# A change to a kernel

A Trainium2 kernel in raw Bass. Each change is traced through the code before it is run; then its result is given, and at the end why.

## The inputs

From the reference program:

~~~python
kernel_name = 'mk_xattn_ffn_d2_seqx_r4_8ca3ec'
~~~

The reference program's inputs, by name, type and shape:

~~~text
x: float32 [64, 128, 256]
ctx_1024: float32 [64, 128, 256]
L0_xattn_Wq: float32 [256, 256]
L0_xattn_bq: float32 [256]
L0_xattn_Wk: float32 [256, 256]
L0_xattn_bk: float32 [256]
L0_xattn_Wv: float32 [256, 256]
L0_xattn_bv: float32 [256]
L0_xattn_Wo: float32 [256, 256]
L0_xattn_bo: float32 [256]
L0_ffn_ln1_w: float32 [256]
L0_ffn_ln1_b: float32 [256]
L0_ffn_ln2_w: float32 [256]
L0_ffn_ln2_b: float32 [256]
L0_ffn_smha_sim: float32 [256, 8]
L0_ffn_smha_gates: float32 [8]
L0_ffn_q_proj: float32 [8, 256, 128]
L0_ffn_k_proj: float32 [8, 256, 128]
L0_ffn_v_proj: float32 [8, 256, 128]
L0_ffn_o_proj: float32 [8, 128, 256]
L0_ffn_moe_sim: float32 [256, 8]
L0_ffn_moe_gates: float32 [8]
L0_ffn_w1: float32 [8, 256, 256]
L0_ffn_w2: float32 [8, 256, 256]
L1_xattn_Wq: float32 [256, 256]
L1_xattn_bq: float32 [256]
L1_xattn_Wk: float32 [256, 256]
L1_xattn_bk: float32 [256]
L1_xattn_Wv: float32 [256, 256]
L1_xattn_bv: float32 [256]
L1_xattn_Wo: float32 [256, 256]
L1_xattn_bo: float32 [256]
L1_ffn_router_w: float32 [8, 256]
L1_ffn_router_b: float32 [8]
L1_ffn_expert_w: float32 [8, 256, 256]
L1_ffn_expert_b: float32 [8, 256]
~~~

## The kernel

This version passes the check below. Parts that the changes do not touch are left out, as marked.

~~~python
from collections import namedtuple
from contextlib import ExitStack
import numpy as np
import concourse.bass as bass
from concourse import mybir
F32 = mybir.dt.float32
F32R = mybir.dt.float32r
BF16 = mybir.dt.bfloat16
U32 = mybir.dt.uint32
I32 = mybir.dt.int32
ALU = mybir.AluOpType
ACT = mybir.ActivationFunctionType
AX = mybir.AxisListType
P = 128
C = 256
KT = C // P
H = 16
D = C // H
E = 8
HID = 128
UH = 4
UNITS = H // UH
LN_EPS = 1e-5
HIDDEN = 1e30
CHUNK = 8
ROW = C + 4
N_SEQ = 64
LARGEST = 3e38
class Named:
    pass
def named(**values):
    return namedtuple("named", values)(*values.values())
def wait(eng, sem, value):
    if isinstance(value, int) and value <= 0:
        return
    eng.wait_ge(sem, value)
def is_(index, value):
    return isinstance(index, int) and index == value
def mm3(pe, out, left, right, first, last):
    pe.matmul(out, left[0], right[0], start=first, stop=False)
    pe.matmul(out, left[1], right[0], start=False, stop=False)
    return pe.matmul(out, left[0], right[1], start=False, stop=last)
class Signals:
    def __init__(self, nc, before=None):
        self.nc, self.before = nc, before
        self.stack, self.all = ExitStack(), []
    def sem(self, name):
        self.all.append(self.stack.enter_context(self.nc.semaphore(name)))
        return self.all[-1]
    def clear_before(self, sp):
        if self.before is not None:
            for sem in self.before.all:
                sp.sem_clear(sem)
# ... lines 54 to 69 stand in the diff
            bits = np.array([rest], np.float32).view(np.uint32) & np.uint32(0xFFFF0000)
            out.append(np.float64(bits.view(np.float32)[0]))
            rest = rest - out[-1]
        return out
    count_q, count_k = np.zeros((P, P)), np.zeros((P, P))
    for j in range(UNITS):
        half, quarter = k % 2 == j // 2, k % 4 == j
        more = 1.5 if j % 2 == j // 2 else 2.0
        for r, (mine, times) in enumerate(((half, 2.0), (quarter, more))):
# ... lines 79 to 96 stand in the diff
        "token": np.arange(N_SEQ)[None, :] * P + k[:, None],
        "tiles": np.tile(np.arange(N_SEQ + E), (P, 1)),
        "rank": np.tile(np.arange(E, 0, -1), (P, 2, 1)),
        "minus_half": np.full((P, 2), -0.5),
        "one": np.ones((P, 1)),
        "euler": np.full((P, 2, E), np.e),
    }
ROWS = [("L0_ffn_smha_gates", E), ("L0_ffn_moe_gates", E), ("L1_ffn_router_b", E)] + [
    (f"{L}_xattn_{n}", C) for L in ("L0", "L1") for n in ("bv", "bo")] + [
    (f"L0_ffn_{n}", C) for n in ("ln1_w", "ln1_b", "ln2_w", "ln2_b")]
FIRST_ROWS = 3 * E + 2 * C
COLUMNS = [(f"{L}_xattn_{n}", 1) for L in ("L0", "L1") for n in ("bq", "bk")] + [
    ("L0_ffn_smha_sim", E), ("L0_ffn_moe_sim", E), ("L1_ffn_router_w", E)]
def layouts(a):
    on_partitions = lambda w: w.reshape(KT, P, -1).transpose(1, 0, 2).reshape(P, -1)
    def score_order(w):
        return w.reshape(-1, UNITS, 2, 2, D).transpose(0, 2, 1, 3, 4).reshape(w.shape)
    def value_order(w):
        return w.reshape(-1, 2, 2, UH, D).transpose(0, 2, 1, 3, 4).reshape(w.shape)
    def output_order(w):
        return w.reshape(KT, 2, UH, D, C).transpose(0, 2, 1, 3, 4).reshape(C, C)
    def attention_weights(wq, wk, wv, wo):
        return np.concatenate([on_partitions(w) for w in (score_order(wq), score_order(wk), value_order(wv),
                                                          output_order(wo))], 1)
    a = dict(a)
    for L in ("L0", "L1"):
        for n in ("bq", "bk"):
            a[f"{L}_xattn_{n}"] = score_order(a[f"{L}_xattn_{n}"])
        a[f"{L}_xattn_bv"] = value_order(a[f"{L}_xattn_bv"])
    n_seq = a["ctx_1024"].shape[0]
    ctx = a["ctx_1024"].reshape(n_seq // 2, 2, P, KT, P).transpose(0, 4, 3, 1, 2).reshape(n_seq // 2, P, KT * 2 * P)
    L0, L1 = ([a[f"{L}_xattn_{n}"] for n in ("Wq", "Wk", "Wv", "Wo")] for L in ("L0", "L1"))
    qkv = np.concatenate([a[f"L0_ffn_{n}_proj"] for n in "qkv"], 2)
    columns = {**a, "L1_ffn_router_w": a["L1_ffn_router_w"].T}
    expert_b = a["L1_ffn_expert_b"].reshape(E * C)
    return {
        "x": a["x"], "ctx": ctx,
        "constants": np.concatenate([c.reshape(P, -1).astype(np.float32) for c in constants().values()], 1),
        "rows": np.concatenate([a[n] for n, _ in ROWS]),
        "columns": np.concatenate([on_partitions(columns[n]) for n, _ in COLUMNS], 1),
        "expert_b": expert_b,
        "weights0": attention_weights(*(w.T for w in L0)),
        "weights1": np.concatenate([on_partitions(w) for w in qkv] + [w for w in a["L0_ffn_o_proj"]], 1),
        "weights2": np.concatenate([on_partitions(w) for n in ("w1", "w2") for w in a[f"L0_ffn_{n}"]], 1),
        "weights3": attention_weights(*L1),
        "weights4": np.concatenate([on_partitions(w.T) for w in a["L1_ffn_expert_w"]], 1),
    }
def busy(pe, S, bank, count):
    for _ in range(count):
        pe.matmul(S.bank[bank], S.before16, S.before16.unsqueeze(1).broadcast_to([P, 4, P]), start=True, stop=True)
class Norm:
    def __init__(self, dve, step):
        self.dve, self.step, self.done = dve, step, 0
    def then(self, ins):
        self.done += 1
        ins.then_inc(self.step, 1)
        self.dve.wait_ge(self.step, self.done)
MEAN_STEPS, VAR_STEPS, SECOND_STEPS = 4, 7, 12
def mean_steps(chain, S, at):
# ... lines 156 to 181 left out
GROUP = 4
# ... lines 183 to 189 left out
    xT_ps = [S.bank[n].rearrange("p (k t) -> p k t", k=KT) for n in (0, 1)]
    dotsT_ps = [S.bank[n][0:E, 0:2 * P] for n in (6, 3)]
    dots_ps = [S.bank[n][:, 0:2 * GROUP * E].rearrange("p (s e) -> p s e", s=2 * GROUP) for n in (2, 7)]
    return xT_ps, dotsT_ps, dots_ps, S.bank[2][:, 0:E]
def sum_columns(pe, S, R, X):
    pe.wait_ge(X.ones_ready, 1)
    for k in range(KT):
        last = pe.matmul(route_banks(S)[3], X.ones[:], R.raw[:, k, :], start=k == 0, stop=k == KT - 1)
    last.then_inc(X.sums_made, 1)
def turn_x(pe, S, X, p):
    wait(pe, X.xT_kept, p - 1)
    for k in range(KT):
        for s in range(2):
            last = pe.transpose(route_banks(S)[0][p % 2][:, k, s * P:(s + 1) * P], S.x[:, 2 * p + s, k * P:(k + 1) * P],
                                S.ident[:])
    last.then_inc(X.xT_made, 1)
def dot_router(pe, S, R, X, p):
    pe.wait_ge(X.xT_kept, p + 1)
    wait(pe, X.dotsT_kept, p - 1)
    for k in range(KT):
        last = pe.matmul(route_banks(S)[1][p % 2], R.raw[:, k, :], X.xT[:, p % 2, k, :], start=k == 0, stop=k == KT - 1)
    last.then_inc(X.dotsT_made, 1)
def turn_dots(pe, S, X, p):
    pe.wait_ge(X.dotsT_kept, p + 1)
    if p < GROUP:
        pe.wait_ge(X.sums_kept, 1)
    for s in range(2):
        last = pe.transpose(route_banks(S)[2][p // GROUP % 2][:, 2 * (p % GROUP) + s, :],
                            X.dotsT[:, p % 2, s * P:(s + 1) * P], S.ident[0:E, 0:E])
    last.then_inc(X.dots_made, 1)
def keep_x(act, S, X, p):
    act.wait_ge(X.xT_made, p + 1)
    wait(act, X.dotsT_made, p - 1)
    act.activation(X.xT[:, p % 2], route_banks(S)[0][p % 2], ACT.Copy).then_inc(X.xT_kept, 1)
def keep_dots(act, S, X, p):
    act.wait_ge(X.dotsT_made, p + 1)
    wait(act, X.dots_made, p - 1)
    act.activation(X.dotsT[:, p % 2], route_banks(S)[1][p % 2], ACT.Copy).then_inc(X.dotsT_kept, 1)
def keep_sums(dve, S, X):
    dve.wait_ge(X.sums_made, 1)
    dve.tensor_copy(X.column_sums[:], route_banks(S)[3]).then_inc(X.sums_kept, 1)
    dve.wait_ge(X.sums_kept, 1)
def describe(dve, S, X, at):
    dve.scalar_tensor_tensor(S.rows[:, at, C], S.mean[:, at], -1.0, S.rstd[:, at], ALU.mult, ALU.mult).then_inc(X.meta, 1)
    dve.tensor_copy(S.rows[:, at, C + 1], S.rstd[:, at]).then_inc(X.meta, 1)
    dve.tensor_copy(S.rows[:, at, C + 3].bitcast(U32), S.token[:, at]).then_inc(X.meta, 1)
def offsets(dve, S, R, X, g):
    size = [P, 2 * GROUP, E]
    shift = S.rows[:, 2 * GROUP * g:2 * GROUP * (g + 1), C].unsqueeze(2).broadcast_to(size)
    over = lambda t: t.unsqueeze(1).broadcast_to(size)
    dve.wait_ge(X.meta, 3 if g < S.n_seq // (2 * GROUP) - 1 else 6)
    dve.tensor_tensor(X.offset[:], over(X.column_sums[:]), shift, ALU.mult).then_inc(X.offset_step, 1)
    dve.wait_ge(X.offset_step, 2 * g + 1)
    dve.tensor_tensor(X.offset[:], X.offset[:], over(R.bias[:]), ALU.add).then_inc(X.offset_step, 1)
    dve.wait_ge(X.offset_step, 2 * g + 2)
def attention(nc, S, L, ctx_dram, W, bias, counted, load_next, signals, first, next_norms, next_table, x_dram=None, R=None, X=None):
    NP = S.n_seq // 2
    early, late = slice(0, S.n_seq - 4), slice(S.n_seq - 2, S.n_seq)
# ... lines 248 to 254 stand in the diff
        sem = lambda name: signals.sem(f"{L}_{name}")
        normed = sb("normed", [P, 2, C])
        ctx_in = sb("ctx_in", [P, 2, KT * 2 * P])
        nT = [sb("nT_hi", [P, KT, 2 * P], F32R), sb("nT_lo", [P, KT, 2 * P], F32R)]
        cT = [sb("cT_hi", [P, 2, KT, 2 * P], F32R), sb("cT_lo", [P, 2, KT, 2 * P], F32R)]
        q_sb = sb("q", [P, KT, 2 * P])
        q_half = sb("q_half", [P, 2, KT, 2 * P])
        kT = sb("kT", [P, 2, KT, 2 * P])
        v_pad = sb("v_pad", [P, 2, 2, 2, 2 * UH, 32])
        probs = sb("probs", [P, UNITS, UH, P])
        probsT = sb("probsT", [P, UNITS, UH, P])
        neg_max = sb("neg_max", [P, UNITS, UH])
        sums, recip = sb("sums", [P, 2, KT, UH, 2]), sb("recip", [P, 2, KT, UH * 2])
        recip_wide = sb("recip_wide", [P, 2, KT, UH * 2 * D])
        o_raw, o_sb = sb("o_raw", [P, 2, 2, KT * P]), sb("o", [P, KT * P])
        oT = [sb("oT_hi", [P, 2, KT, P], F32R), sb("oT_lo", [P, 2, KT, P], F32R)]
        score_bank = [S.bank[u].rearrange("p (h k) -> p h k", h=UH) for u in range(UNITS)]
        pT_ps = [S.bank[n].rearrange("p (h k) -> p h k", h=UH) for n in (4, 0, 4, 4)]
        o_ps = S.bank[5].rearrange("p (z m q) -> p z m q", z=2, m=KT)
        nT_ps, k_ps = (S.bank[6].rearrange("p (k t) -> p k t", k=KT) for _ in range(2))
        v_ps = S.bank[6].rearrange("p (s c) -> p s c", s=2)
        q_ps = S.bank[7].rearrange("p (k t) -> p k t", k=KT)
        y_ps = S.bank[7].rearrange("p (s c) -> p s c", s=2)
        ctx_loaded = [sem("ctx_even_loaded"), sem("ctx_odd_loaded")]
        n_ready, bo_added, x_done = sem("n_ready"), sem("bo_added"), sem("x_done")
        tn_ready, nhi_ready, nlo_ready = sem("tn_ready"), sem("nhi_ready"), sem("nlo_ready")
        chi_ready, clo_ready = sem("chi_ready"), sem("clo_ready")
        q_made, k_made, v_made, y_made = sem("q_made"), sem("k_made"), sem("v_made"), sem("y_made")
        q_ready, kT_ready, v_ready, v_cleared = sem("q_ready"), sem("kT_ready"), sem("v_ready"), sem("v_cleared")
        halves_ready = sem("halves_ready")
        scores_ready, max_ready, exp_done = sem("scores_ready"), sem("max_ready"), sem("exp_done")
        pT_made, pT_ready, pv_done, o_kept = sem("pT_made"), sem("pT_ready"), sem("pv_done"), sem("o_kept")
        recip_done, recip_spread, recip_turned = sem("recip_done"), sem("recip_spread"), sem("recip_turned")
        o_done, o_ready, stats_done = sem("o_done"), sem("o_ready"), sem("stats_done")
        whi_ready, wlo_ready = sem("whi_ready"), sem("wlo_ready")
        late_step, late_root, late_ready = sem("late_step"), sem("late_root"), sem("late_ready")
        next_step, next_root = sem("next_step"), sem("next_root")
        pieces = attention_pieces(S, W)
        BY_ORDER = (1, 2, 0, 3)
        more = lambda p, ahead: not any(is_(p, NP - 1 - d) for d in range(ahead))
        def pairs(eng, step, unrolled=False):
            if unrolled:
                for p in range(NP):
                    step(p, p % 2)
                return
            for p in range(HEAD):
                step(p, p % 2)
            if NP > HEAD + 4:
                with eng.Fori(HEAD // 2, NP // 2 - 2) as i:
                    for b in range(2):
                        step(2 * i + b, b)
            for p in range(NP - 4, NP):
                step(p, p % 2)
        with nc.Block() as block:
            @block.sync
            def _(sp):
                def load(p, b):
                    wait(sp, clo_ready, p - 1)
# ... lines 313 to 321 left out
                    load_x(sp, S, x_dram, 4)
                    load_x(sp, S, x_dram, 5)
                    load(3, 1)
                    load_x(sp, S, x_dram, 6)
                    load_x(sp, S, x_dram, 7)
                    S.load_rows(sp)
                wait(sp, wlo_ready, len(pieces))
                next_loaded = load_next(sp)
                if NP > 4:
                    with sp.Fori(2 if first else 1, NP // 2 - 1) as i:
                        for b in range(2):
                            load(2 * i + b, b)
                for b in range(2):
                    load(NP - 2 + b, b)
                if first:
                    sp.wait_ge(S.rows_loaded, 16)
                wait(sp, *next_loaded)
            @block.tensor
            def _(pe):
                def turn_n(p):
                    wait(pe, n_ready, p + 1)
                    wait(pe, v_ready, p)
                    for k in range(KT):
                        for s in range(2):
                            last = pe.transpose(nT_ps[:, k, s * P:(s + 1) * P],
                                                normed[:, s, k * P:(k + 1) * P], S.ident[:])
                    last.then_inc(tn_ready, 1)
                def project_k(p, b):
                    pe.wait_ge(clo_ready, p + 1)
                    pe.wait_ge(nlo_ready, p + 1)
                    for m in range(KT):
                        for k in range(KT):
                            last = mm3(pe, k_ps[:, m, :], [w[:, 1, k, m * P:(m + 1) * P] for w in (W.hi, W.lo)],
                                       [t[:, b, k, :] for t in cT], k == 0, k == KT - 1)
                    last.then_inc(k_made, 1)
                def project_v(p, b):
                    pe.wait_ge(kT_ready, p + 1)
                    for s in range(2):
                        for k in range(KT):
                            last = mm3(pe, v_ps[:, s, :], [t[:, b, k, s * P:(s + 1) * P] for t in cT],
                                       [w[:, 2, k, :] for w in (W.hi, W.lo)], k == 0, k == KT - 1)
                    last.then_inc(v_made, 1)
                def project_q(p, m):
                    if m == 0:
                        pe.wait_ge(nlo_ready, p + 1)
                        wait(pe, x_done, p - 2)
                    for k in range(KT):
                        last = mm3(pe, q_ps[:, m, :], [w[:, 0, k, m * P:(m + 1) * P] for w in (W.hi, W.lo)],
                                   [t[:, k, :] for t in nT], k == 0, k == KT - 1)
                    last.then_inc(q_made, 1)
                def project_o(p, s):
                    if s == 0:
                        pe.wait_ge(o_ready, 2 * p + 2)
                        if is_(p, NP - 1) or is_(p, NP - 2):
                            pe.wait_ge(x_done, p)
                        else:
                            pe.wait_ge(q_ready, p + 3)
                    for k in range(KT):
                        last = mm3(pe, y_ps[:, s, :], [t[:, s, k, :] for t in oT],
# ... lines 381 to 395 stand in the diff
                    for i in range(UH):
                        m, e = divmod(i, 2)
                        for u in range(UNITS):
                            at = slice(32 * u, 32 * u + 32)
                            last = pe.matmul(score_bank[u][:, i, :], q_half[at, e, m, s * P:(s + 1) * P],
                                             kT[at, b, m, s * P:(s + 1) * P], start=False, stop=True,
                                             skip_group_check=True)
                    last.then_inc(scores_ready, 1)
                def turn_p(p, k):
                    wait(pe, exp_done, UP * p + k + 1)
                    if k % UNITS != 1:
                        wait(pe, pT_ready, UP * p + k - (k % UNITS == 2))
                    for i in range(UH):
                        last = pe.transpose(pT_ps[k % UNITS][:, i, :], probs[:, k % UNITS, i, :], S.ident[:])
                    last.then_inc(pT_made, 1)
                def times_v(p, b, k):
                    s, u = divmod(k, UNITS)
                    m, e = divmod(u, 2)
                    wait(pe, pT_ready, UP * p + k + 1)
                    if u == 0:
                        wait(pe, o_kept, 2 * p + s)
                    if k == 0:
                        pe.wait_ge(v_ready, p + 1)
                    for i in range(UH):
                        last = pe.matmul(o_ps[32 * i:32 * (i + 1), 0, m, :], v_pad[:, b, s, e, UH * m + i, :],
                                         probsT[:, u, i, :], start=u == 0, stop=True, skip_group_check=True)
                    last.then_inc(pv_done, 1)
                def turn_recip(p, s):
                    pe.wait_ge(recip_spread, 2 * p + s + 1)
                    for m in range(KT):
                        last = pe.transpose(o_ps[:, 1, m, :], recip_wide[:, s, m, :], S.ident[:])
                    last.then_inc(recip_turned, 1)
                def step(p, b):
                    for s in range(2):
                        before = (p, b, UNITS) if s else (p - 1, 1 - b, UP)
                        exists = s == 1 or not is_(p, 0)
                        score(p, b, s)
                        if exists:
                            turn_p(before[0], before[2] - 1)
                        if s == 0 and more(p, 1):
                            project_v(p + 1, 1 - b)
                        if s == 1 and more(p, 2):
                            project_k(p + 2, b)
                        if exists:
                            for u in range(UNITS, 0, -1):
                                times_v(before[0], before[1], before[2] - u)
                        turn_p(p, UNITS * s)
                        if exists:
                            turn_recip(before[0], before[2] // UNITS - 1)
                        for half in range(2):
                            if s == 0 and more(p, 1):
                                project_q(p + 1, half)
                            if s == 1 and not is_(p, 0):
                                project_o(p - 1, half)
                        turn_p(p, UNITS * s + 1)
                        turn_p(p, UNITS * s + 2)
                        if s == 0 and more(p, 2):
                            turn_n(p + 2)
                turn_n(0)
# ... lines 455 to 464 left out
                pairs(pe, step)
                turn_p(NP - 1, UP - 1)
# ... lines 467 to 469 left out
                for u in range(UNITS, 0, -1):
                    times_v(NP - 1, 1, UP - u)
# ... lines 472 to 489 left out
            def _(act):
# ... lines 491 to 518 left out
                def exps(p, k):
                    s, u = divmod(k, UNITS)
                    act.wait_ge(max_ready, UP * p + k + 1)
                    wait(act, pT_made, UP * p + k - UNITS + 1)
                    if u == 0:
                        wait(act, recip_done, 2 * p + s - 1)
                    for i in range(UH):
                        last = act.activation(probs[:, k % UNITS, i, :], score_bank[u][:, i, :], ACT.Exp,
                                              bias=neg_max[:, u, i:i + 1], scale=-1.0,
                                              accum_out=sums[:, s, u // 2, i, u % 2:u % 2 + 1])
                    last.then_inc(exp_done, 1)
# ... lines 530 to 567 left out
                pairs(act, step, True)
# ... lines 569 to 584 left out
            def _(dve):
# ... lines 586 to 588 left out
                def keep_v(p, b):
                    dve.wait_ge(v_made, p + 1)
                    wait(dve, pv_done, UP * (p - 1))
                    for e in range(2):
                        half = slice(e * P, (e + 1) * P)
# ... lines 594 to 599 left out
                def row_max(p, k):
                    dve.wait_ge(scores_ready, 2 * p + k // UNITS + 1)
                    u = k % UNITS
                    dve.tensor_reduce(neg_max[:, u, :], score_bank[u], AX.X, ALU.min).then_inc(max_ready, 1)
                def keep_p(p, k):
                    dve.wait_ge(pT_made, UP * p + k + 1)
                    wait(dve, pv_done, UP * p + k - UNITS + 1)
                    dve.tensor_copy(probsT[:, k % UNITS], pT_ps[k % UNITS]).then_inc(pT_ready, 1)
                def invert(p, s):
                    dve.wait_ge(exp_done, UP * p + (s + 1) * UNITS)
                    wait(dve, recip_spread, 2 * p + s - 1)
                    dve.reciprocal(recip[:, s], sums[:, s].rearrange("p m h e -> p m (h e)")).then_inc(recip_done, 1)
                def keep_o(p, s):
                    n = 2 * p + s
                    dve.wait_ge(pv_done, UP * p + (s + 1) * UNITS)
# ... lines 615 to 628 left out
                def step(p, b):
                    for s in range(2):
                        before = (p, 0) if s else (p - 1, 1)
                        exists = s == 1 or not is_(p, 0)
                        row_max(p, UNITS * s)
                        if exists:
                            keep_p(before[0], UNITS * before[1] + UNITS - 1)
# ... lines 636 to 638 left out
                        if exists:
                            keep_o(*before)
# ... lines 641 to 706 left out
                pairs(dve, step, True)
                chain = Norm(dve, next_step)
                keep_p(NP - 1, UP - 1)
# ... lines 710 to 734 left out
            def _(pool):
# ... lines 736 to 739 left out
                def split_q(p):
# ... lines 741 to 743 left out
                    for e in range(2):
                        last = pool.tensor_tensor(q_half[:, e].rearrange("p k t -> p (k t)"), flat,
                                                  S.head_half[:, e:e + 1].broadcast_to([P, KT * 2 * P]), ALU.mult)
# ... lines 747 to 753 left out
                def spread(p, s):
                    pool.wait_ge(recip_done, 2 * p + s + 1)
                    wait(pool, recip_turned, 2 * p + s - 1)
                    narrow = recip[:, s].rearrange("p m g -> p (m g)").unsqueeze(2).broadcast_to([P, KT * 2 * UH, D])
                    pool.tensor_tensor(recip_wide[:, s].rearrange("p m (g d) -> p (m g) d", d=D), narrow,
                                       S.one.unsqueeze(2).broadcast_to([P, KT * 2 * UH, D]), ALU.mult).then_inc(recip_spread, 1)
# ... lines 760 to 784 left out
                def root(at, n):
                    pool.wait_ge(late_step, VAR_STEPS * n)
                    pool.tensor_tensor(S.rstd[:, at], S.var[:, at], S.minus_half[:, 0:1].broadcast_to([P, at.stop - at.start]),
# ... lines 788 to 795 left out
                pairs(pool, step, True)
# ... lines 797 to 801 left out
def normalize_gate(dve, chain, G):
# ... lines 803 to 805 left out
    then(dve.tensor_tensor(G.sim[:], G.sim[:], G.norm[:].unsqueeze(1).broadcast_to([P, KT, E]), ALU.mult))
# ... lines 807 to 858 left out
def gate_after(dve, T, out, exp_done, step, index, ready):
# ... lines 860 to 866 left out
    dve.wait_ge(exp_done, index + 1)
# ... lines 868 to 873 left out
def parities(eng, count, step, ahead=2, begin=0, unrolled=False):
    if unrolled:
        for n in range(begin, count):
            step(n, n % 2)
        return
    for n in range(begin, ahead):
# ... lines 880 to 886 left out
def mixture_attention(nc, S, L, W, G, ln_w, ln_b, next_ln, hs_dram, load_next, signals):
    NS = S.n_seq
    late, early = slice(NS - 4, NS), slice(0, NS - 2)
    Q3 = 3 * HID
    ORDER = (3, 0, 1, 2, 5, 4, 7, 6)
    with ExitStack() as mem:
# ... lines 893 to 919 left out
        names = ("n_made scaled n_ready squared guarded rooted tn_ready nhi_ready nlo_ready first_made first_read "
                 "gate_step gate_exp gate_ready kept q_even_made q_odd_made even_added odd_read odd_added "
                 "turned qkT_ready scored max_ready exp_done recip_done pT_made pT_ready attn_made "
# ... lines 923 to 936 left out
        has = lambda s, ahead: not any(is_(s, NS - 1 - d) for d in range(ahead))
        with nc.Block() as block:
# ... lines 939 to 961 left out
            def _(pe):
# ... lines 963 to 995 left out
                def turn_p(s):
                    pe.wait_ge(M.exp_done, s + 1)
                    wait(pe, M.pT_ready, s)
                    pe.transpose(pT_ps, probs[:], S.ident[:]).then_inc(M.pT_made, 1)
                def times_v(s, b):
                    pe.wait_ge(M.pT_ready, s + 1)
# ... lines 1002 to 1056 left out
            def _(act):
# ... lines 1058 to 1093 left out
                def exps(s):
# ... lines 1095 to 1097 left out
                    act.activation(probs[:], masked[:], ACT.Exp, bias=neg_max[:], scale=-1.0, accum_out=row_sum[:]).then_inc(M.exp_done, 1)
                def keep_p(s):
                    act.wait_ge(M.pT_made, s + 1)
                    wait(act, M.attn_made, s)
                    act.activation(probsT[:], pT_ps, ACT.Copy).then_inc(M.pT_ready, 1)
# ... lines 1103 to 1185 left out
            def _(dve):
# ... lines 1187 to 1193 left out
                def gate_first(s):
                    dve.wait_ge(M.first_made, s + 1)
                    dve.wait_ge(M.rooted, s + 1)
                    gate_before(S, dve, T, G, dots_ps.unsqueeze(1), M.gate_step, s)
# ... lines 1198 to 1214 left out
                def row_max(s):
                    dve.wait_ge(M.scored, s + 1)
                    wait(dve, M.exp_done, s)
                    dve.memset(S.carrier[:, 0:1], 0.0)
                    dve.tensor_tensor_reduce(masked[:], scores, S.hidden[:], 1.0, LARGEST, ALU.add, ALU.min, neg_max[:]
                                             ).then_inc(M.max_ready, 1)
                def sum_scale(s):
                    dve.wait_ge(M.exp_done, s + 1)
# ... lines 1223 to 1290 left out
                def affine_next():
                    w, b = (t[:].unsqueeze(1).broadcast_to([P, 2, C]) for t in next_ln)
# ... lines 1293 to 1350 left out
            def _(pool):
# ... lines 1352 to 1383 left out
                def step(s, b):
# ... lines 1385 to 1399 left out
                    halves = S.minus_half[:, 0:1].broadcast_to([P, 4])
# ... lines 1401 to 1426 left out
def mixture_mlp(nc, S, L, W, G, ln_w, ln_b, hs_dram, load_next, signals):
    NS = S.n_seq
    NP = NS // 2
    late = slice(NS - 2, NS)
    early = slice(0, NS - 2)
    with ExitStack() as mem:
# ... lines 1433 to 1464 left out
        has = lambda p, ahead: not any(is_(p, NP - 1 - d) for d in range(ahead))
        with nc.Block() as block:
            @block.sync
            def _(sp):
# ... lines 1469 to 1479 left out
                parities(sp, NP, step, 4, begin=4)
                wait(sp, *next_loaded)
            @block.tensor
            def _(pe):
# ... lines 1484 to 1504 left out
                def up(p, b, e):
# ... lines 1506 to 1523 left out
                def step(p, b):
                    for e in range(E):
# ... lines 1526 to 1529 left out
                        up(p, b, e)
# ... lines 1531 to 1710 left out
            def _(pool):
# ... lines 1712 to 1718 left out
                def affine(p):
                    pool.wait_ge(M.n_made, p)
                    wide = lambda t: t[:].unsqueeze(1).broadcast_to([P, 2, C])
# ... lines 1722 to 1743 left out
def routed_experts(nc, S, L, W, R, X, bias_dram, out_dram, signals):
    NP = S.n_seq // 2
    early, late = slice(0, S.n_seq - 4), slice(S.n_seq - 4, S.n_seq)
# ... lines 1747 to 1754 left out
    with ExitStack() as mem:
# ... lines 1756 to 1785 left out
        names = ("set bias_loaded bias_rounded bias_split whi_ready wlo_ready shifted logit_step gate_step logits_ready exp_done "
# ... lines 1787 to 1792 left out
        with nc.Block() as block:
# ... lines 1794 to 1815 left out
            def _(pe):
                def places(g):
# ... lines 1818 to 1820 left out
                    pe.matmul(flat(place_ps[g % 2]), S.before16, flat(chosen[:, g]), start=True, stop=True)
                    for s in range(GS - 1):
                        rest = GS - 1 - s
                        last = pe.matmul(place_ps[g % 2][:, s + 1:, :], X.ones16[:],
                                         chosen[:, g, s, :].unsqueeze(1).broadcast_to([P, rest, E]),
                                         start=False, stop=True, skip_group_check=True)
                    if g:
                        pe.wait_ge(M.so_far_ready, g)
                        last = pe.matmul(place_ps[g % 2], X.ones16[:],
                                         so_far16[:, g - 1, :].unsqueeze(1).broadcast_to([P, GS, E]),
                                         start=False, stop=True, skip_group_check=True)
# ... lines 1832 to 1880 left out
            def _(act):
# ... lines 1882 to 1884 left out
                for p in range(GROUP, NP):
# ... lines 1886 to 1888 left out
                    if p == GROUP + 1 or p > 2 * GROUP and p % GROUP == 2:
                        act.wait_ge(M.logits_ready, p // GROUP)
                        act.activation(exp[:], logit[:], ACT.Exp).then_inc(M.exp_done, 1)
# ... lines 1892 to 1894 left out
                act.activation(exp[:], logit[:], ACT.Exp).then_inc(M.exp_done, 1)
# ... lines 1896 to 1916 left out
            def _(dve):
                tt = dve.tensor_tensor
                wide = lambda t: t[:].unsqueeze(2).broadcast_to([P, GS, E])
                over = lambda t: t.unsqueeze(1).broadcast_to([P, GS, E])
# ... lines 1921 to 1927 left out
                def choose(g):
                    at = slice(GS * g, GS * (g + 1))
                    by_token = lambda t: t.unsqueeze(2).broadcast_to([P, GS, E])
# ... lines 1931 to 1950 left out
                def weigh(g):
                    then = chain(M.weighed, 3 * g)
                    dve.wait_ge(M.exp_done, g + 1)
                    then(dve.tensor_reduce(total[:], exp[:], AX.X, ALU.add))
                    then(dve.reciprocal(weight[:, g, :], total[:]))
                    then(dve.tensor_copy(S.rows[:, GS * g:GS * (g + 1), C + 2], weight[:, g, :]))
# ... lines 1957 to 1963 left out
                def table():
                    then = chain(M.table_step, 0)
                    c0, c1, c2, c3 = (sums[:, n, :] for n in range(4))
                    new = slice(E, 2 * E)
                    dve.wait_ge(M.count_made, 1)
                    then(dve.tensor_copy(count[:], count_ps[0:1, :]))
                    then(tt(many[:], count[:].unsqueeze(2).broadcast_to([1, E, TOKENS // P]),
                            S.token[0:1, :].unsqueeze(1).broadcast_to([1, E, TOKENS // P]), ALU.is_gt))
# ... lines 1972 to 1975 left out
                    by_tile = lambda t: t.unsqueeze(1).broadcast_to([1, TILES, E])
                    then(tt(passed[:], S.tiles[0:1, :].unsqueeze(2).broadcast_to([1, TILES, E]), by_tile(c3[:, new]), ALU.is_ge))
# ... lines 1978 to 2000 left out
                def split_bias():
                    dve.wait_ge(M.bias_loaded, 16)
                    dve.scalar_tensor_tensor(minus_two[:], S.ident[:, 0:1].broadcast_to([P, P]), -1.0,
                                             S.ident[:, 1:2].broadcast_to([P, P]), ALU.mult, ALU.subtract).then_inc(M.bias_rounded, 1)
# ... lines 2005 to 2039 left out
            def _(pool):
                pool.wait_ge(late_step, VAR_STEPS)
                pool.tensor_tensor(S.rstd[:, late], S.var[:, late], S.minus_half[:, 0:1].broadcast_to([P, 4]), ALU.pow
                                   ).then_inc(late_root, 1)
                pool.wait_ge(X.meta, 3)
                for s in range(S.n_seq):
# ... lines 2046 to 2050 left out
                    pool.indirect_dma_start(sorted_rows, bass.IndirectOffsetOnAxis(slots[:, s:s + 1], 0),
                                            S.rows[:, s, :], None).then_inc(M.scattered_most if s == S.n_seq - 5 else M.scattered, 16)
# ... lines 2053 to 2058 left out
def load_x(dma, S, a, n):
    at = slice(n * CHUNK, (n + 1) * CHUNK)
    dma.dma_start(S.x[:, at, :], a["x"][at].rearrange("s t c -> t s c")).then_inc(S.x_loaded[n], 16)
def x_stats(dve, S, n, begin, count):
    dve.wait_ge(S.x_loaded[n], 16)
    for s in range(n * CHUNK + begin, n * CHUNK + begin + count):
        last = dve.bn_stats(S.stats[:, s, :], S.x[:, s, :])
    last.then_inc(S.x_measured, 1)
def setup(nc, S, a, gates, R):
    loaded, columns_loaded, gates_loaded = S.sem("setup_loaded"), S.sem("columns_loaded"), S.sem("gates_loaded")
    S.weights_loaded, S.rows_loaded = S.sem("weights0_loaded"), S.sem("rows_loaded")
    S.x_loaded = [S.sem(f"x{n}_loaded") for n in range(S.n_seq // CHUNK)]
    S.x_measured = S.sem("x_measured")
    first = slice(0, CHUNK)
    step, worked, squared, made, rooted = (S.sem(f"setup_{n}") for n in ("step", "worked", "squared", "made", "rooted"))
    chunk_step, chunk_root, gate_step = S.sem("chunk_step"), S.sem("chunk_root"), S.sem("gates_step")
    rows = lambda begin, end: (S.row_tile[:, begin:end], a["rows"][begin:end].partition_broadcast(P))
    S.load_rows = lambda dma: dma.dma_start(*rows(FIRST_ROWS, sum(w for _, w in ROWS))).then_inc(S.rows_loaded, 16)
# ... lines 2077 to 2084 left out
    S.finish_gates = finish_gates
    with nc.sbuf_tensor("setup_ones", [P, P], F32) as ones, nc.Block() as block:
        @block.sync
        def _(sp):
            sp.dma_start(S.columns[:], a["columns"]).then_inc(columns_loaded, 16)
            sp.dma_start(*rows(0, 3 * E)).then_inc(gates_loaded, 16)
# ... lines 2091 to 2095 left out
        def _(act):
            act.dma_start(S.raw[:, 0:4 * KT * C], a["weights0"]).then_inc(S.weights_loaded, 16)
            act.dma_start(*rows(3 * E, FIRST_ROWS)).then_inc(loaded, 16)
            for n, G in enumerate(gates):
                act.wait_ge(step, 2 * n + 2)
                act.activation(G.norm[:], G.norm[:], ACT.Sqrt).then_inc(rooted, 1)
            act.wait_ge(gates_loaded, 16)
            for G in gates:
                act.activation(G.gates[:], G.gates[:], ACT.Exp, scale=-1.0).then_inc(rooted, 1)
        @block.tensor
        def _(pe):
            for n, G in enumerate(gates):
                pe.wait_ge(worked, n + 2)
                pe.matmul(S.bank[n][:, 0:KT * E], ones[:], G.work[:].rearrange("p k e -> p (k e)"),
                          start=True, stop=True).then_inc(squared, 1)
        @block.vector
        def _(dve):
            chain, chunk = Norm(dve, step), Norm(dve, chunk_step)
            dve.memset(ones[:], 1.0).then_inc(worked, 1)
            dve.wait_ge(columns_loaded, 16)
            for G in gates:
                dve.tensor_tensor(G.work[:], G.sim[:], G.sim[:], ALU.mult).then_inc(worked, 1)
            for n, G in enumerate(gates):
                measure_gate(dve, chain, G, S.bank[n], squared, n)
            for begin in (0, 4):
                x_stats(dve, S, 0, begin, 4)
            dve.wait_ge(S.x_measured, 2)
            mean_steps(chunk, S, first)
            var_steps(chunk, S, first)
            dve.wait_ge(chunk_root, 1)
            shift_by(dve, S, first, S.shift, S.rstd)
        @block.gpsimd
        def _(pool):
            pool.wait_ge(loaded, 2 * 16)
            pool.wait_ge(chunk_step, VAR_STEPS)
            pool.tensor_tensor(S.rstd[:, first], S.var[:, first], S.minus_half[:, 0:1].broadcast_to([P, CHUNK]), ALU.pow
                               ).then_inc(chunk_root, 1)
def program(nc, a, out):
    with ExitStack() as mem:
        def sb(name, shape, dt=F32):
            return mem.enter_context(nc.sbuf_tensor(name, shape, dt))
        S = Named()
        S.n_seq = a["x"].shape[0]
        S.sem = lambda name: mem.enter_context(nc.semaphore(name))
        S.bank = [mem.enter_context(nc.psum_tensor(f"bank{n}", [P, 512], F32))[:] for n in range(8)]
        S.rows = sb("x_all", [P, S.n_seq, ROW])
        S.x = S.rows[:, :, 0:C]
        S.stats = sb("stats", [P, S.n_seq, 6])
        S.mean, S.var, S.root = (sb(n, [P, S.n_seq]) for n in ("mean", "var", "root"))
        S.rstd, S.rstd2 = sb("rstd", [P, S.n_seq]), sb("rstd2", [P, S.n_seq])
        S.shift, S.shift2 = S.var, S.root
        S.raw = sb("raw_weights", [P, 2 * E * KT * C])
        S.ffn_normed = sb("ffn_normed", [P, 2, C])
        S.carrier, S.warm = sb("carrier", [P, 2]), sb("warm", [P, 1])
        def parts(tile, widths):
            ends = np.cumsum(widths)
            return [tile[:, int(e) - w:int(e)] for e, w in zip(ends, widths)]
        shapes = {n: c.shape[1:] for n, c in constants().items()}
        widths = [int(np.prod(s)) for s in shapes.values()]
        S.constants = sb("constants", [P, sum(widths)])
# ... lines 2156 to 2163 stand in the diff
        row = dict(zip([n for n, _ in ROWS], parts(S.row_tile, [w for _, w in ROWS])))
        S.columns = sb("columns", [P, KT * sum(w for _, w in COLUMNS)])
        column = dict(zip([n for n, _ in COLUMNS], parts(S.columns, [KT * w for _, w in COLUMNS])))
        by_expert = lambda name: column[name].rearrange("p (k e) -> p k e", k=KT)
        def gate(name, split):
            return named(sim=by_expert(f"{name}_sim"), work=sb(f"{name}_work", [P, KT, E]), norm=sb(f"{name}_norm", [P, E]),
                         split=sb(f"{name}_split", [P, KT, 2 * E], F32R)[:] if split else None, gates=row[f"{name}_gates"])
        B = {L: named(q=column[f"{L}_bq"], k=column[f"{L}_bk"], v=row[f"{L}_bv"], o=row[f"{L}_bo"])
             for L in ("L0_xattn", "L1_xattn")}
        ln1, ln2 = ((row[f"L0_ffn_{n}_w"], row[f"L0_ffn_{n}_b"]) for n in ("ln1", "ln2"))
        attention_gate, mlp_gate = gate("L0_ffn_smha", False), gate("L0_ffn_moe", True)
        R = named(raw=by_expert("L1_ffn_router_w"), split=sb("router_split", [P, KT, 2 * E], F32R)[:],
                  bias=row["L1_ffn_router_b"])
        hs_dram = nc.dram_tensor("hs", a["x"].shape, F32).ap()
        def weights(own, name, shape):
            return [own.enter_context(nc.sbuf_tensor(f"{name}_{part}", shape, F32R)) for part in ("hi", "lo")]
        weights_loaded = [S.sem(f"weights{n}_loaded") for n in range(1, 5)]
        def load_weights(n):
            def start(dma):
                source = a[f"weights{n}"]
                dma.dma_start(S.raw[:, 0:source.shape[1]], source).then_inc(weights_loaded[n - 1], 16)
                return weights_loaded[n - 1], 16
            return start
        setup(nc, S, a, (attention_gate, mlp_gate), R)
        with ExitStack() as own:
            W = Named()
            W.hi, W.lo = weights(own, "W0", [P, 4, KT, C])
            signals = Signals(nc)
            attention(nc, S, "L0", a["ctx"], W, B["L0_xattn"], True, load_weights(1), signals, True, 2, ACT.Exp, a)
        with ExitStack() as own:
            W = Named()
            Q3 = 3 * HID
            flat = weights(own, "W1", [P, E * KT * Q3 + KT * E])
            ends = np.cumsum([KT * (Q3 + (E if e == 1 else 0)) for e in range(E)])
            W.hi, W.lo = ([t[:, int(end) - KT * width:int(end)].rearrange("p (k w) -> p k w", k=KT)
                           for end, width in zip(ends, [Q3 + (E if e == 1 else 0) for e in range(E)])] for t in flat)
            W.o_hi, W.o_lo = weights(own, "W1_o", [P, E, C])
            raw = S.raw[:, 0:E * KT * 3 * HID].rearrange("p (e k w) -> p e k w", e=E, k=KT)
            raw_o = S.raw[:, E * KT * 3 * HID:].rearrange("p (e c) -> p e c", e=E)
            gate_columns = [t[1][:, :, Q3:] for t in (W.hi, W.lo)]
            W.pieces = ([(*gate_columns, attention_gate.sim)]
                        + [(W.hi[e][:, :, 0:Q3], W.lo[e][:, :, 0:Q3], raw[:, e]) for e in (1, 3, 0, 2, 5, 4, 7, 6)]
                        + [(W.o_hi[:, e:e + 4], W.o_lo[:, e:e + 4], raw_o[:, e:e + 4]) for e in (0, 4)])
            before, signals = signals, Signals(nc, signals)
            mixture_attention(nc, S, "M1", W, attention_gate, *ln1, ln2, hs_dram, load_weights(2), signals)
            before.stack.close()
        with ExitStack() as own:
            W = Named()
            W.hi, W.lo = weights(own, "W2", [P, 2, E, KT, C])
            raw = S.raw[:].rearrange("p (w e k c) -> p w e k c", w=2, e=E, k=KT)
            W.pieces = [(W.hi[:, w, e], W.lo[:, w, e], raw[:, w, e]) for e in range(E) for w in range(2)]
            before, signals = signals, Signals(nc, signals)
            mixture_mlp(nc, S, "M2", W, mlp_gate, *ln2, hs_dram, load_weights(3), signals)
            before.stack.close()
        X = routing(nc, mem, S.sem)
        with ExitStack() as own:
            W = Named()
            W.hi, W.lo = weights(own, "W3", [P, 4, KT, C])
            before, signals = signals, Signals(nc, signals)
            attention(nc, S, "L1", a["ctx"], W, B["L1_xattn"], False, load_weights(4), signals, False, 1, ACT.Exp, R=R, X=X)
            before.stack.close()
        with ExitStack() as own:
# ... lines 2226 to 2228 left out
            before, signals = signals, Signals(nc, signals)
            routed_experts(nc, S, "M4", W, R, X, a["expert_b"], out, signals)
            before.stack.close()
            signals.stack.close()
def kernel(**inputs):
# ... lines 2234 to 2237 left out
    for name, value in layouts({n: np.asarray(v) for n, v in inputs.items()}).items():
        value = np.ascontiguousarray(value)
# ... lines 2240 to 2244 left out
~~~

## The check

Each version is built for the chip and then run in the instruction-level simulator with its race detector on. The run must end, and the outputs must be finite and agree with the reference within bounds. A version can fail by a data race, a semaphore race, a deadlock, NaN or inf, wrong values, a read of memory that it has not written, or a refusal by the build. The simulator fills memory that was never written with NaN and refuses most reads of bytes that still belong to an earlier tile.

## Change 1, to the kernel above

~~~diff
--- before.py
+++ after.py
@@ -54,16 +54,16 @@
 def constants():
     k = np.arange(P)
     causal = k[:, None] <= k[None, :]
-    pairs, triples = 2 * 32 - 6 - 12, 12
-    of_three = (2.0 ** np.array([75, 24, -27]), np.array([0.0, 2.0 ** -51, 1.0]), 2.0 ** 51)
-    of_two = (2.0 ** np.array([63, -20]), np.array([0.0, 2.0 ** -20]), 2.0 ** 63)
-    hide_q, hide_k, begin = np.zeros((2, P, P)), np.zeros((2, P, P)), 0
-    for n, (rows, keys, later) in enumerate([of_three] * triples + [of_two] * pairs):
-        end = begin + len(rows)
+    size, apart, hidden = 5, 51, 24
+    starts = [n * size if n < 24 else 24 * size + (n - 24) * (size - 1) for n in range(26)] + [P]
+    hide_q, hide_k = np.zeros((P, P)), np.zeros((P, P))
+    for n, (begin, end) in enumerate(zip(starts, starts[1:])):
+        up = apart * np.arange(end - begin - 1, -1, -1)
         for u in range(UNITS):
-            at = (n // 32, 32 * u + (n if n < 32 else n - 32 + 6))
-            hide_q[at][begin:end], hide_k[at][begin:end], hide_k[at][end:] = rows, keys, later
-        begin = end
+            at = 32 * u + 6 + n
+            hide_q[at, begin:end] = 2.0 ** (hidden - 127.0 + up)
+            hide_k[at, begin + 1:end] = 2.0 ** (127.0 - apart - up[1:])
+            hide_k[at, end:] = 2.0 ** 127
     def thirds(v):
         out, rest = [], np.float64(v)
         for _ in range(3):
@@ -79,18 +79,15 @@
             for n, part in enumerate(thirds(-np.log(times))):
                 count_q[32 * j + 3 * r + n] = mine
                 count_k[32 * j + 3 * r + n] = mine * part
-    counted = (k % 32 < 6)[:, None]
     def packed(v):
         bits = v.astype(np.float32).view(np.uint32) >> np.uint32(16)
         return np.ascontiguousarray(bits.astype(np.uint16)).view(np.float32)
     return {
         "ident": np.eye(P),
         "hidden": np.where(causal.T, 0.0, HIDDEN),
-        "hide_q": packed(hide_q[0]),
-        "hide_k": packed(hide_k[0]),
-        "rest_q": packed(np.where(counted, count_q, hide_q[1])),
-        "rest_k": packed(hide_k[1]),
-        "rest_count_k": packed(np.where(counted, count_k, hide_k[1])),
+        "mask_q": packed(hide_q + count_q),
+        "mask_k": packed(hide_k),
+        "mask_count_k": packed(hide_k + count_k),
         "head_half": (k[:, None] // D % 2 == np.arange(2)[None, :]) * -D ** -0.5,
         "before": packed(1.0 * (k[:, None] < k[None, :])),
         "region": np.tile(np.arange(E) * (N_SEQ * P + P), (P, 1)),
@@ -248,7 +245,7 @@
     HEAD = 10 if first else 2
     second, third = slice(CHUNK, 3 * CHUNK), slice(3 * CHUNK, S.n_seq)
     UP = 2 * UNITS
-    rest_k16 = S.rest_count_k16 if counted else S.rest_k16
+    mask_k16 = S.mask_count_k16 if counted else S.mask_k16
     with ExitStack() as mem:
         def sb(name, shape, dt=F32):
             return mem.enter_context(nc.sbuf_tensor(f"{L}_{name}", shape, dt))
@@ -381,15 +378,13 @@
                                    [w[:, 3, k, :] for w in (W.hi, W.lo)], k == 0, k == KT - 1)
                     last.then_inc(y_made, 1)
                 def score(p, b, s):
-                    for q16, k16, start in ((S.hide_q16, S.hide_k16, True), (S.rest_q16, rest_k16, False)):
-                        for u in range(UNITS):
-                            at = slice(32 * u, 32 * u + 32)
-                            if start:
-                                wait(pe, exp_done, UP * p + UNITS * (s - 1) + u + 1)
-                            if start and u == 0:
-                                wait(pe, pT_ready, UP * p + UNITS * (s - 1) + 2)
-                            pe.matmul(score_bank[u], q16[at, :], k16[at, :].unsqueeze(1).broadcast_to([32, UH, P]),
-                                      start=start, stop=True, skip_group_check=not start)
+                    for u in range(UNITS):
+                        at = slice(32 * u, 32 * u + 32)
+                        wait(pe, exp_done, UP * p + UNITS * (s - 1) + u + 1)
+                        if u == 0:
+                            wait(pe, pT_ready, UP * p + UNITS * (s - 1) + 2)
+                        pe.matmul(score_bank[u], S.mask_q16[at, :], mask_k16[at, :].unsqueeze(1).broadcast_to([32, UH, P]),
+                                  start=True, stop=True)
                     if s == 0:
                         pe.wait_ge(halves_ready, p + 1)
                         pe.wait_ge(kT_ready, p + 1)
@@ -2156,8 +2151,8 @@
         c = dict(zip(shapes, parts(S.constants, widths)))
         S.ident, S.hidden, S.head_half, S.minus_half = c["ident"], c["hidden"], c["head_half"], c["minus_half"]
         S.one = c["one"]
-        S.hide_q16, S.hide_k16, S.rest_q16, S.rest_k16, S.rest_count_k16, S.before16 = (
-            c[n].bitcast(BF16) for n in ("hide_q", "hide_k", "rest_q", "rest_k", "rest_count_k", "before"))
+        S.mask_q16, S.mask_k16, S.mask_count_k16, S.before16 = (
+            c[n].bitcast(BF16) for n in ("mask_q", "mask_k", "mask_count_k", "before"))
         S.region, S.token, S.tiles = c["region"], c["token"], c["tiles"]
         S.rank, S.euler = (c[n].rearrange("p (s e) -> p s e", e=E) for n in ("rank", "euler"))
         S.row_tile = sb("rows", [P, sum(w for _, w in ROWS)])
~~~

### Trace

1. The diff in order.
- `constants()`: the hiding table becomes one table of 26 rows per 32-row strip. `hide_q` and `hide_k` go from [2, P, P] to [P, P].
- Returned constants: five packed masks become `mask_q`, `mask_k` and `mask_count_k`; `counted` goes.
- `attention`: `mask_k16` replaces `rest_k16`.
- `score`: two mask matmuls per bank (banks 0 to 3) become one with `start=True`. It touches waits on `exp_done` and `pT_ready`.
- `program`: the bitcast names change.

2. Do the rows fit the strips? `starts` gives 5n for n < 24 (0 to 115), then 120, 124 and the final 128. That makes 24 groups of five and two of four, 128 queries in all. The row is `32 * u + 6 + n`, so 6 to 31 in strip 0 and 102 to 127 in strip 3. Counting uses `32 * j + 3 * r + n`, rows 0 to 5. The sums `hide_q + count_q` and `hide_k + count_k` never overlap, so truncation in `packed` meets a single power of two or one of the count parts.

3. Uncounted layer: `mask_q` still carries `count_q`, but `mask_k` is zero in rows 0 to 5. Those finite entries times zero add zero, as rows 0 to 5 of `rest_k` did.

4. Are the constants themselves finite? For size 5, `up` is 204, 153, 102, 51, 0. The query entries are 2^101, 2^50, 2^-1, 2^-52, 2^-103. The keys inside the group from its second on are 2^-77, 2^-26, 2^25, 2^76, and every later key is 2^127. All are normal bf16 values. 2^127 has bits 0x7F00; a packed fp32 word with that high half has exponent 254, so it is neither inf nor NaN. The DMA of the table is clean.

5. What are the products? Query i and key j of a group give exponent -103 + 51(4-i) + 76 - 51(4-j) = -27 + 51(j-i).
- The diagonal gets 2^-27 for j from 1, earlier keys at most 2^-78, and key j = 0 gets zero. Visible scores are not disturbed.
- j-i = 1 gives 2^24, j-i = 2 gives 2^75, j-i = 3 gives 2^126.
- i = 0, j = 4 gives 2^101 * 2^76 = 2^177.
- Later keys get 2^(24 + up): 2^24, 2^75, 2^126, 2^177 and 2^228 for i = 4, 3, 2, 1, 0.

6. Does anything in the matmul limit 2^177 and 2^228? The output `score_bank[u]` is a view of `bank{n}`, declared `F32`, and the Trainium skill's PSUM page has TensorE writing fp32 there for a matmul. The largest fp32 is just under 2^128. Query 0 with key 4 or key 5 therefore gives +inf. The removed table stayed within range: 2^75 * 2^51 = 2^126, and 2^63 * 2^63 = 2^126. Overflow is thus new.

7. First trip, p = 0, s = 0, u = 0: the `exp_done` value is UNITS * (-1) + 1 = -3 and `pT_ready` is -2, so `wait` returns at once. The mask matmul writes 512 columns of bank 0. Row 6 has `mask_q` 2^101 at query 0 and `mask_k` 2^127 at keys 5 to 127, broadcast to four heads. Those entries, finite operands all, become +inf on every schedule. Middle groups repeat it. Group 24 (size 4) has `up` 153, so query 120 times keys from 124 gives 2^177. Group 25 reaches at most 2^126.

8. Does the inf turn into NaN later? The q-k matmuls use `start=False` onto bits set across the whole bank, so finite values are added to +inf, giving +inf. Nothing in the mask is negative infinite, and each query has one hiding row. `tensor_reduce(..., ALU.min)` picks the finite visible minimum. `ACT.Exp` with `scale=-1.0` and finite `bias` forms -inf, and the ScalarE page of the Trainium skill records exp of -Inf as 0. `accum_out` sums finite numbers. No subtraction of infinities appears, so a mathematically right answer is conceivable on the chip. The check also names inf as a failure, and the score bank itself, read by both `row_max` and `exps`, contains it.

9. Is the single-pass flag legal? The first matmul now carries `start=True, stop=True` over all 512 columns and 128 output partitions. The following q-k matmuls write `score_bank[u][:, i, :]` with `start=False` and `skip_group_check=True`. The Trainium skill says a matmul without `first_mm` adds where the bit is set; the first one set them all. The removed middle matmul was not needed for that.

10. Waits of the removed pass: `exp_done` and `pT_ready` were issued only under `start`. Both survive with identical values. For p = 10, s = 1, u = 3: `exp_done` 80 + 0 + 4 = 84 and `pT_ready` at u = 0 is 82. For p = 31, s = 1: `exp_done` 249 to 252, `pT_ready` 250. The second pass had no wait of its own, so no ordering disappears.

11. Collisions between row tiles: strip u writes bank u in the mask matmul, and the later q-k matmuls also use strip u for bank u. No two row tiles share a bank. The bank 0 reuse by `pT_ps[1]` is guarded by the kept `pT_ready` wait.

12. Names: `S.mask_q16`, `S.mask_k16` and `S.mask_count_k16` come from keys that `constants()` returns, and widths follow from `constants()`, so the SBUF tile shrinks. No printed line still reads the old names; the left-out lines cannot be judged.

13. Weighing: layout, waits, flags and the visible values hold. One effect stands out and occurs on every schedule: +inf in PSUM from the first mask matmul, met before any output. The softmax would absorb it if inf were tolerated in intermediates, which keeps a pass possible. With inf counted as a failure wherever it turns up, the forecast is a stop on non-finite scores.

Verdict before the run: it produces NaN or inf (chance of passing: 36 in 100).

### Result

The version produced NaN or inf.

~~~text
NonfiniteError: unnamed has 3172 nonfinite elements, 19.3603515625%
~~~

## Trying a fix

Steps 6 and 7 find it: 2^177 and 2^228 overflow fp32. Per head, 24 groups give 1 + 2 * (128 - end) each, 3168, and group 24 gives 4: exactly 3172 of 128 * 128, or 19.36%. The exponents set by `apart` and `hidden` must keep every product below 2^128.

~~~diff
--- before.py
+++ after.py
@@ -55,5 +55,5 @@
     k = np.arange(P)
     causal = k[:, None] <= k[None, :]
-    size, apart, hidden = 5, 51, 24
+    size, apart, hidden = 5, 30, 7
     starts = [n * size if n < 24 else 24 * size + (n - 24) * (size - 1) for n in range(26)] + [P]
     hide_q, hide_k = np.zeros((P, P)), np.zeros((P, P))
~~~

The largest product becomes 2^(7 + 4 * 30) = 2^127, finite in fp32; query entries reach down to 2^-120, still normal bf16. The diagonal residue is 2^-23. The new risk is the smallest hiding value, 128: scores with a spread near 100 would let hidden keys leak, and the residue could tip a near tie in routing. Ordinary normalized scores should leave room for both, and no wait, flag or table shape changes. Chance of passing: 88 in 100.

The patched version passed the check.

The run confirms that exponents 30 and 7 keep the products finite and that a hiding value of 2^7 with a residue of 2^-23 stays within the bounds on the drawn inputs. It does not bound the spread of scores for other inputs, and the patched version was not run on a chip. The patch cures the fault and keeps the single pass with its 26 rows per strip. It gives up the margin of the hiding value 2^24.

## Why change 1 failed

The rule is a budget of exponents. With a group of n queries, the last query must still hide later keys by 2^`hidden`, and each earlier query is `apart` higher, so the largest product is 2^(`hidden` + (n - 1) * `apart`), and the diagonal keeps 2^(`hidden` - `apart`). The fp32 output of the `F32` banks sets the limit, just under 2^128. Before the change, groups of three and two peaked at 2^126.

On a chip the effect is unclear (not run): ScalarE's exp of -Inf is measured as 0, so softmax could absorb it, but what TensorE writes on overflow was not tried.

The trace in hindsight. The forecast was right. Steps 5 to 7 decided it, and they hold. Step 7 lists only part of the overflow (query 0 at keys 5 to 127); step 5 supplies key 4 and query 1. Step 8 left open whether an infinity that softmax might absorb would be tolerated; the result settles that the check does not tolerate it. Step 12 left the left-out lines open for the old names; the patched version built and passed, so no use of them stopped it.

To carry over. When a mask made from products of powers of two is packed into fewer rows, add the exponents of every query and key pair that meets, later groups included, and compare the largest with the fp32 limit, since finite operands do not make a finite product.
